# A change to a kernel

A Trainium2 kernel in raw Bass. Each change is traced through the code before it is run; then its result is given, and at the end why.

## The inputs

From the reference program:

~~~python
kernel_name = 'mk_flamingo_gated_d4_seqx_r8_870fe3'
~~~

The reference program's inputs, by name, type and shape:

~~~text
x: float32 [64, 128, 128]
ctx_1024: float32 [64, 120, 128]
mask_1x1xSxS2_ik1: int32 [1, 1, 128, 120]
g_xattn: float32 [4]
g_ffn: float32 [4]
L0_xattn_Wq: float32 [8, 8]
L0_xattn_Wk: float32 [8, 8]
L0_xattn_Wv: float32 [8, 8]
L0_xattn_Wo: float32 [128, 128]
L0_xattn_bo: float32 [128]
L0_ffn_rW1: float32 [64, 128]
L0_ffn_rb1: float32 [64]
L0_ffn_ln_g: float32 [64]
L0_ffn_ln_b: float32 [64]
L0_ffn_rW2: float32 [8, 64]
L0_ffn_rb2: float32 [8]
L0_ffn_qW: float32 [8, 128, 128]
L0_ffn_qb: float32 [8, 128]
L0_ffn_kW: float32 [8, 128, 128]
L0_ffn_kb: float32 [8, 128]
L0_ffn_vW: float32 [8, 128, 128]
L0_ffn_vb: float32 [8, 128]
L0_ffn_oW: float32 [8, 128, 128]
L0_ffn_ob: float32 [8, 128]
L1_xattn_W_out: float32 [128, 128]
L1_ffn_gate_w: float32 [128, 32]
L1_ffn_gate_b: float32 [32]
L1_ffn_w1: float32 [32, 128, 512]
L1_ffn_b1: float32 [32, 512]
L1_ffn_w2: float32 [32, 512, 128]
L1_ffn_b2: float32 [32, 128]
L2_xattn_Wq: float32 [128, 128]
L2_xattn_Wk: float32 [128, 128]
L2_xattn_Wv: float32 [128, 128]
L2_xattn_Wo: float32 [128, 128]
L2_ffn_gate_w: float32 [128, 8]
L2_ffn_w1: float32 [8, 128, 512]
L2_ffn_w2: float32 [8, 512, 128]
L3_xattn_w_sim: float32 [384]
L3_xattn_b_sim: float32 [1]
L3_xattn_W_qv: float32 [512, 128]
L3_xattn_b_qv: float32 [128]
L3_ffn_Win: float32 [128, 64]
L3_ffn_bin_: float32 [64]
L3_ffn_W1: float32 [64, 16]
L3_ffn_b1: float32 [64, 16]
L3_ffn_W2: float32 [64, 16]
L3_ffn_b2: float32 [64]
L3_ffn_Wout: float32 [64, 128]
L3_ffn_bout: float32 [128]
~~~

## The kernel

This version passes the check below. Parts that the changes do not touch are left out, as marked.

~~~python
from contextlib import ExitStack
import concourse.bass as bass
from concourse import mybir
F32 = mybir.dt.float32
F16 = mybir.dt.float16
BF16 = mybir.dt.bfloat16
U32 = mybir.dt.uint32
ALU = mybir.AluOpType
ACT = mybir.ActivationFunctionType
AX = mybir.AxisListType
P = 128
B = 64
S = 128
D = 128
NC = 120
T = B * S
HEADS = 16
HD = D // HEADS
# ... lines 19 to 23 left out
EPS = 1e-5
# ... lines 25 to 27 left out
TILE = 64
KROWS = TERMS * 2 * HD
MAXROW = KROWS
def strided(ap, offset, dims):
    return bass.AP(tensor=ap.tensor, offset=offset, ap=dims)
STAGES = ('x0', 'f0', 'x1', 'f1', 'x2', 'f2', 'x3', 'f3')
class Core:
    def __init__(self, nc, ctx):
        self.nc, self.ctx, self.names, self.numbers = nc, ctx, {}, set()
        sb = self.sb
        self.x = sb("x", [P, B, D])
        self.xnT = sb("xnT", [P, B * S])
        self.ctxT = sb("ctxT", [P, B * NC])
# ... lines 41 to 46 stand in the diff
        self.mlp_in = sb("mlp_in", [P, M3])
        self.mlp_w = sb("mlp_w", [P, 3 * I3 + 2 + D])
        self.mlp_bias = sb("mlp_bias", [P, D])
    def sb(self, name, shape, dt=F32, ctx=None):
        return (ctx or self.ctx).enter_context(self.nc.sbuf_tensor(self.unique(name), shape, dt))
    def ps(self, name, shape, ctx, dt=F32):
        return ctx.enter_context(self.nc.psum_tensor(self.unique(name), shape, dt))
# ... lines 54 to 56 left out
    def sem(self, name, ctx):
        s = ctx.enter_context(self.nc.semaphore(name))
        self.numbers.add(s.num)
        return s
# ... lines 61 to 63 left out
def load_inputs(nc, core, inp):
    x, ident = core.x, core.ident
    GB = 4
    steps = B // GB
    with ExitStack() as ctx:
# ... lines 69 to 75 stand in the diff
            @block.sync
            def _(sp):
                sp.dma_start(gates[:, 0:4], inp["g_xattn"].partition_broadcast(P)).then_inc(s_g, 16)
                sp.dma_start(gates[:, 4:8], inp["g_ffn"].partition_broadcast(P)).then_inc(s_g, 16)
                xv = inp["x"].rearrange("b s d -> s b d")
                sp.sem_inc(s_tr, 2)
                with sp.Fori(0, steps // 2) as it:
                    for par in range(2):
                        g = it * 2 + par
# ... lines 85 to 92 stand in the diff
                pool.wait_ge(s_zero, 1)
                pool.affine_select(out=ident[:, :], in_=ident[:, :], compare_op=ALU.not_equal, fill=1.0, base=0,
                                   pattern=[[-1, P]], channel_multiplier=1).then_inc(s_ident, 1)
                pool.wait_ge(s_ident, 1)
                pool.tensor_copy(core.ident_bf[:, :], ident[:, :]).then_inc(s_ident, 1)
                pool.wait_ge(s_ident, 2)
            @block.tensor
            def _(pe):
                pe.wait_ge(s_ident, 1)
                pe.sem_inc(s_out, 2)
# ... lines 103 to 111 left out
            def _(act):
                act.wait_ge(s_g, 32)
                act.activation(core.tanh_g[:, :], gates[:, :], ACT.Tanh).then_inc(s_g, 1)
                act.wait_ge(s_g, 33)
                with act.Fori(0, steps // 2) as it:
                    for par in range(2):
                        g = it * 2 + par
                        act.wait_ge(s_tr, g + 3)
                        act.activation(core.ctxT[:, bass.ds(g * (GB * NC), GB * NC)], pc[par][:, :],
                                       ACT.Copy).then_inc(s_out, 1)
                act.wait_ge(s_out, steps + 2)
def layernorm_transpose(nc, core, name, rows=None):
    x = core.x
    GB = 4
    steps = B // GB
# ... lines 127 to 133 stand in the diff
        KEEP = 2 if rows is None else PER
        xn = [core.sb(f"xn{i}", [P, GB, D], ctx=ctx) for i in range(KEEP)]
        pT = [core.ps(f"pT{i}", [P, GB * S], ctx) for i in range(2)]
        s_st, s_ar, s_std, s_rstd, s_xn_dve, s_xn_act, s_tr, s_out = (
            core.sem(f"{name}_{n}", ctx) for n in ("st", "ar", "std", "rstd", "xn_dve", "xn_act", "tr", "out"))
        s_row = [core.sem(f"{name}_row{i}", ctx) for i in range(KEEP)]
        with nc.Block() as block:
            @block.sync
            def _(sp):
                if rows is not None:
                    for s in s_row:
                        sp.sem_inc(s, 16)
# ... lines 146 to 220 left out
            def _(act):
# ... lines 222 to 225 left out
                def take(g, par):
                    act.wait_ge(s_tr, g + 3)
                    act.activation(core.xnT[:, bass.ds(g * (GB * S), GB * S)], pT[par][:, :],
                                   ACT.Copy).then_inc(s_out, 1)
                def apply(part):
                    act.wait_ge(s_rstd, part * 5 + 5)
                    for k in range(PER):
# ... lines 233 to 236 left out
                        for j in range(2, GB):
                            b = g * GB + j
                            ins = act.activation(xn[k % KEEP][:, j, :], x[:, b, :], ACT.Identity,
                                                 bias=shift[:, bass.ds(b, 1)], scale=core.rstd[:, bass.ds(b, 1)])
                        ins.then_inc(s_xn_act, 1)
                        if not isinstance(g, int) or g > 0:
                            take(g - 1, (k - 1) % 2)
                root(0)
                root(1)
                apply(0)
                with act.Fori(1, PARTS - 1) as part:
                    root(part + 1)
                    apply(part)
# ... lines 250 to 255 stand in the diff
        with nc.Block() as block:
            @block.sync
            def _(sp):
                ov = out.rearrange("b s d -> s b d")
                for g in range(4):
                    sp.dma_start(ov[:, 16 * g:16 * g + 16, :], core.x[:, 16 * g:16 * g + 16, :]).then_inc(s_st, 16)
                sp.wait_ge(s_st, 64)
def head_attention(nc, core, name, wq, wk, wv, wo, scale, mask=None, ctx_keys=True, experts=1, gate=None, coef=None,
# ... lines 264 to 266 left out
    U = B
# ... lines 268 to 271 left out
    N = experts * U
    softmax = not sigmoid
    staged = experts > 1
    krows = KROWS + 1 if softmax and mask is None else KROWS
    x, ident = core.x, core.ident
    with ExitStack() as ctx:
        def sb(n, shape, dt=F32):
            return core.sb(f"{name}_{n}", shape, dt, ctx)
        def sem(n):
            return core.sem(f"{name}_{n}", ctx)
# ... lines 282 to 318 left out
        s_const, s_zero, s_clear, s_ones, s_mask = (sem(n) for n in ("const", "zero", "clear", "ones", "mask"))
# ... lines 320 to 325 left out
            sem(n) for n in ("pv", "v", "score", "max", "mt", "neg", "negd", "st", "prob"))
        s_av, s_o, s_rec, s_norm, s_out, s_upd, s_bias, s_scaled = (
# ... lines 328 to 334 stand in the diff
        FREE = (s_qke, s_qlo, s_klo, s_bounce[0], s_bounce[1], s_pv, s_v, s_max, s_mt, s_neg, s_negd, s_st, s_prob, s_av, s_o,
                s_rec, s_norm, s_out, s_upd)
        def cnt(s, n):
            return n + AHEAD[id(s)]
# ... lines 339 to 370 left out
        with nc.Block() as block:
# ... lines 372 to 717 left out
            def _(dve):
# ... lines 719 to 743 left out
                def invert(u, done, n, i):
                    dve.wait_ge(s_sums[n], done * 32 + 32)
                    dve.wait_ge(s_norm, cnt(s_norm, u - 1))
                    dve.reciprocal(recip[i][:, :], sums[n][:, i, :]).then_inc(s_rec, 1)
                def update(u, k):
                    dve.wait_ge(s_out, cnt(s_out, u + 1))
                    if mask is not None:
                        dve.wait_ge(s_bias, u + 17)
# ... lines 752 to 757 stand in the diff
                        maxima(u, 0, i)
                    if live[6] and softmax:
                        n = (s.j - 6) // 2 % 2
                        invert(u - 6, s.it * 2 + (s.j - 6) // 4, n, i)
                    if s.scores and softmax:
                        maxima(u, 1, i)
                    if live[8]:
# ... lines 765 to 770 stand in the diff
        slot(i, i % unroll, lambda d, i=i: 0 <= i - d < n)
    with eng.Fori(lead // unroll, n // unroll) as it:
        for j in range(unroll):
            slot(it * unroll + j, j, lambda d: True)
# ... lines 775 to 777 left out
    def __init__(self, core, name, ctx, ahead=0):
        self.sem, self.ahead = core.sem(name, ctx), ahead
    def after(self, steps):
        return steps + self.ahead
# ... lines 782 to 785 left out
def project_tokens(nc, core, name, srcT, w, M, dst, bias=None):
    GB = 4
    steps = B // GB
# ... lines 789 to 791 left out
        rows = [core.sb(f"rows{i}", [P, GB * S], ctx=ctx) for i in range(2)]
        ps_r = [core.ps(f"ps_r{i}", [P, GB * S], ctx) for i in range(2)]
        ps_t = [core.ps(f"ps_t{i}", [P, GB * P], ctx) for i in range(2)]
        s_w = core.sem(f"{name}_w", ctx)
        s_mm, s_rows, s_tr, s_out = (Signal(core, f"{name}_{n}", ctx, a) for n, a in
                                     (("mm", 0), ("rows", 2), ("tr", 2), ("out", 2)))
        with nc.Block() as block:
            @block.sync
            def _(sp):
                start_ahead(sp, (s_rows, s_tr, s_out))
                sp.dma_start(w_sb[:, :], w).then_inc(s_w, 16)
                if bias is not None:
                    sp.dma_start(b_sb[:, :], bias).then_inc(s_w, 16)
                sp.wait_ge(s_w, 32 if bias is not None else 16)
# ... lines 806 to 834 left out
            def _(dve):
                def slot(i, j, live):
                    dve.wait_ge(s_tr.sem, s_tr.after(i + 1))
                    dve.tensor_copy(dst[:, bass.ds(i * GB, GB), :],
                                    ps_t[j][:, :].rearrange("p (b m) -> p b m", b=GB)[:, :, 0:M]).then_inc(s_out.sem, 1)
                skewed(dve, steps, 0, 2, slot)
                dve.wait_ge(s_out.sem, s_out.after(steps))
def transpose_tokens(nc, core, name, src, dstT):
    GB = 4
    steps = B // GB
# ... lines 845 to 847 left out
        s_in, s_tr, s_out = (Signal(core, f"{name}_{n}", ctx, a) for n, a in (("in", 0), ("tr", 2), ("out", 2)))
        with nc.Block() as block:
            @block.sync
            def _(sp):
                start_ahead(sp, (s_tr, s_out))
            @block.vector
            def _(dve):
                def slot(i, j, live):
                    dve.wait_ge(s_tr.sem, s_tr.after(i - 1))
                    dve.tensor_copy(tile[j][:, :, :], src[:, bass.ds(i * GB, GB), :]).then_inc(s_in.sem, 1)
                skewed(dve, steps, 0, 2, slot)
            @block.tensor
            def _(pe):
                def slot(i, j, live):
                    pe.wait_ge(s_in.sem, i + 1)
                    pe.wait_ge(s_out.sem, s_out.after(i - 1))
                    for b in range(GB):
                        mm = pe.transpose(ps_t[j][:, b * S:(b + 1) * S], tile[j][:, b, :], core.ident[:, :])
                    mm.then_inc(s_tr.sem, 1)
                skewed(pe, steps, 0, 2, slot)
            @block.scalar
            def _(act):
                def slot(i, j, live):
                    act.wait_ge(s_tr.sem, s_tr.after(i + 1))
                    act.activation(dstT[:, bass.ds(i * (GB * S), GB * S)], ps_t[j][:, :], ACT.Copy).then_inc(s_out.sem, 1)
                skewed(act, steps, 0, 2, slot)
                act.wait_ge(s_out.sem, s_out.after(steps))
def top_two(nc, core, name, logits, E, oh, w, rank=None):
# ... lines 876 to 880 left out
        tmp = core.sb("tmp", [P, B, E], ctx=ctx)
        ex = core.sb("ex", [P, B], ctx=ctx)
        s_desc, s_step, s_exp = (core.sem(f"{name}_{n}", ctx) for n in ("desc", "step", "exp"))
# ... lines 884 to 887 left out
            def _(pool):
                pool.iota(desc_i[:, :], [[-1, E]], base=E, channel_multiplier=0).then_inc(s_desc, 1)
                pool.wait_ge(s_desc, 1)
                pool.tensor_copy(desc[:, :], desc_i[:, :]).then_inc(s_desc, 1)
                pool.wait_ge(s_desc, 2)
# ... lines 893 to 895 left out
                def step(ins):
                    done[0] += 1
                    ins.then_inc(s_step, 1)
                    dve.wait_ge(s_step, done[0])
# ... lines 900 to 916 left out
            def _(act):
                act.wait_ge(s_step, 12)
                act.activation(ex[:, :], top[1][:, :], ACT.Exp).then_inc(s_exp, 1)
# ... lines 920 to 960 left out
                def _(pe):
                    pe.wait_ge(s_rows, 16 * (4 * SETS + SETS * E0 + 1))
                    for i in range(2):
                        pe.matmul(ps_row[i][:, :], one[:, :], bias_rows[:, i * 4:i * 4 + 4, :].rearrange("a e n -> a (e n)"),
                                  start=True, stop=False, skip_group_check=True)
                    for e in range(E0):
                        mm = pe.matmul(ps_row[e // 4][:, e % 4 * D:(e % 4 + 1) * D], value_bias[:, e:e + 1], out_rows[:, e, :],
                                       start=False, stop=True, skip_group_check=True)
                    mm.then_inc(s_fold, 1)
# ... lines 970 to 988 left out
                def _(pool):
                    pool.memset(mhalf[:, :], -0.5).then_inc(s_pow, 1)
                    pool.memset(one[:, :], 1.0).then_inc(s_clear, 1)
                    pool.memset(bias_steps[:, :, :], 0.0).then_inc(s_clear, 1)
                    pool.wait_ge(s_pow, 1)
                    pool.wait_ge(s_step, 7)
                    pool.tensor_tensor(rstd[:, :], tmp[0][:, :], mhalf[:, :], ALU.pow).then_inc(s_pow, 1)
                    pool.wait_ge(s_mlp, 240)
                    pool.tensor_copy(core.mlp_in[:, :], w_in_rep[:, :].rearrange("d (m i) -> d m i", i=I3)[:, :, 0])
# ... lines 998 to 1000 left out
                    def step(ins):
                        done[0] += 1
                        ins.then_inc(s_step, 1)
                        dve.wait_ge(s_step, done[0])
# ... lines 1005 to 1041 left out
        s_step = core.sem(f"{name}_step", ctx)
# ... lines 1043 to 1055 left out
def add_expert_bias(nc, core, name, by_token, bias_steps, s_diag):
    x = core.x
    TILES = B * E0 // P
    PER = P // E0
# ... lines 1060 to 1063 left out
        s_turned, s_gate, s_bias, s_add = (core.sem(f"{name}_{n}", ctx) for n in ("turned", "gate", "bias", "add"))
# ... lines 1065 to 1080 left out
            def _(act):
                act.wait_ge(s_turned, 1)
                act.activation(gate_t[:, :, :].rearrange("p m q -> p (m q)"), ps_t[:, :], ACT.Copy).then_inc(s_gate, 1)
            @block.vector
            def _(dve):
                for m in range(TILES):
                    for n in range(4):
                        dve.wait_ge(s_bias, m * 4 + n + 1)
                        xb = x[:, PER * m + 4 * n:PER * m + 4 * n + 4, :].rearrange("p b d -> p (b d)")
                        dve.tensor_tensor(xb, ps_b[n][:, :], xb, ALU.add).then_inc(s_add, 1)
                dve.wait_ge(s_add, 4 * TILES)
def context_attention(nc, core, name, w_out, scale, coef, mix=None):
    GB = 4
    steps = B // GB
    with ExitStack() as ctx:
# ... lines 1096 to 1103 left out
        by = [core.sb(f"{name}_by{i}", [P, GB], ctx=ctx) for i in range(4)]
        if mix is None:
            w_o = core.sb(f"{name}_w_o", [P, D], ctx=ctx)
        else:
# ... lines 1108 to 1112 left out
            bias = core.sb(f"{name}_bias", [P, D], ctx=ctx)
        ps_s, ps_t, ps_a, ps_o = ([core.ps(f"{name}_{n}{i}", [P, 512], ctx) for i in range(2)]
                                  for n in ("ps_s", "ps_t", "ps_a", "ps_o"))
        s_w, s_small, s_zero = (core.sem(f"{name}_{n}", ctx) for n in ("w", "small", "zero"))
        s_val = [core.sem(f"{name}_val{i}", ctx) for i in range(4)]
        s_query, s_score, s_max, s_exp, s_rec, s_pn, s_tr, s_pt, s_av, s_at, s_out, s_upd = (
# ... lines 1119 to 1124 stand in the diff
            def _(sp):
                start_ahead(sp, (s_query, s_score, s_max, s_exp, s_rec, s_pn, s_tr, s_pt, s_av, s_at, s_out, s_upd,
                                 s_xs, s_wf, s_xa))
                if mix is None:
                    sp.dma_start(w_o[:, :], w_out).then_inc(s_w, 16)
                else:
                    sp.dma_start(w_sim[:, :], mix[0]).then_inc(s_w, 16)
                    sp.dma_start(w4[:, :, :], mix[1]).then_inc(s_w, 16)
                    sp.dma_start(bias[:, :], mix[3].partition_broadcast(P)).then_inc(s_w, 16)
# ... lines 1134 to 1139 left out
                sp.wait_ge(s_w, wdma)
            @block.gpsimd
            def _(pool):
                for i in range(2):
                    pool.memset(probs[i][:, :, :], 0.0).then_inc(s_zero, 1)
                pool.wait_ge(s_zero, 2)
                def slot(i, j, live):
                    if live(2):
                        pool.wait_ge(s_out.sem, s_out.after(i - 3))
                        pool.tensor_tensor(xs[j % 2][:, :], core.xnT[:, bass.ds(i * (GB * S) - 2 * GB * S, GB * S)],
# ... lines 1150 to 1156 stand in the diff
                act.wait_ge(s_w, wdma)
                act.wait_ge(s_zero, 2)
                def slot(i, j, live):
                    p = j % 2
                    if live(0):
                        act.wait_ge(s_score.sem, s_score.after(i - 1))
                        src = core.xnT[:, bass.ds(i * (GB * S), GB * S)]
                        if mix is None:
                            ins = act.activation(query[p][:, :], src, ACT.Copy)
                        else:
                            ins = act.activation(query[p][:, :], src, ACT.Identity, bias=w_sim[:, 1:2],
                                                 scale=w_sim[:, 0:1])
# ... lines 1169 to 1235 left out
            def _(dve):
                dve.wait_ge(s_w, wdma)
                def slot(i, j, live):
# ... lines 1239 to 1247 left out
                    if live(1):
# ... lines 1249 to 1251 left out
                        if mix is None:
                            dve.wait_ge(s_upd.sem, s_upd.after(i - 4))
# ... lines 1254 to 1259 left out
                    if live(2) and mix is None:
                        dve.wait_ge(s_av.sem, s_av.after(i - 1))
                        dve.wait_ge(s_out.sem, s_out.after(i - 3))
                        dve.tensor_copy(attT[p][:, :], ps_a[p][:, :]).then_inc(s_at.sem, 1)
                    if live(3):
# ... lines 1265 to 1276 stand in the diff
                            ins = dve.scalar_tensor_tensor(w_first[p][:, b, :], w4[:, 3, :],
                                                           mix[2][:, bass.ds(i * GB + (b - 2 * GB), 1)], w4[:, 0, :],
                                                           ALU.mult, ALU.add)
                        ins.then_inc(s_wf.sem, 1)
                        dve.wait_ge(s_at.sem, s_at.after(i - 1))
                        dve.tensor_tensor(xa[p][:, :], attT[p][:, :],
                                          core.xnT[:, bass.ds(i * (GB * S) - 2 * GB * S, GB * S)], ALU.mult
                                          ).then_inc(s_xa.sem, 1)
# ... lines 1285 to 1295 stand in the diff
    with ExitStack() as ctx:
        own = core.sb("own", [P, B, 1], ctx=ctx)
        best = core.sb("best", [P, P], ctx=ctx)
        wide = nc.dram_tensor(f"{name}_wide", (B, S), F32, kind="Internal").ap()
        project_tokens(nc, core, f"{name}p", core.xnT, w1, 1, own, b_sim)
        with ExitStack() as ictx:
# ... lines 1302 to 1307 left out
            s_w, s_zero, s_tr, s_step, s_store = (core.sem(f"{name}_{n}", ictx) for n in
# ... lines 1309 to 1312 left out
                def _(sp):
                    start_ahead(sp, (s_query, s_score, s_best))
                    sp.dma_start(w[:, :], w_sim).then_inc(s_w, 16)
                    sp.wait_ge(s_w, 16)
                    sp.wait_ge(s_step, 5)
                    sp.dma_start(wide, spreadw[0:B, :]).then_inc(s_store, 16)
                    sp.wait_ge(s_store, 16)
                @block.gpsimd
                def _(pool):
                    pool.memset(best[:, :], 0.0).then_inc(s_zero, 1)
                    pool.wait_ge(s_zero, 1)
# ... lines 1324 to 1372 left out
                def _(sp):
                    start_ahead(sp, (s_prod, s_hc))
                    def slot(i, j, live):
                        sp.wait_ge(s_prod.sem, s_prod.after(i - 1))
                        src = wide[bass.ds(i * GB, GB), :].rearrange("b s -> (b s)").partition_broadcast(P)
                        sp.dma_start(rows[j][:, :], src).then_inc(s_in[j], 16)
                    skewed(sp, steps, 0, 2, slot)
                @block.gpsimd
                def _(pool):
                    def slot(i, j, live):
                        pool.wait_ge(s_in[j], i * 8 + 16 - 8 * j)
                        pool.wait_ge(s_hc.sem, s_hc.after(i - 1))
                        pool.tensor_tensor(prod[j][:, :], rows[j][:, :], core.xnT[:, bass.ds(i * (GB * S), GB * S)],
                                           ALU.mult).then_inc(s_prod.sem, 1)
                    skewed(pool, steps, 0, 2, slot)
                @block.vector
                def _(dve):
                    def slot(i, j, live):
                        dve.wait_ge(s_prod.sem, s_prod.after(i + 1))
                        dve.tensor_reduce(hc[:, bass.ds(i * GB, GB)],
                                          prod[j][:, :].rearrange("p (b s) -> p b s", b=GB), AX.X,
                                          ALU.add).then_inc(s_hc.sem, 1)
                    skewed(dve, steps, 0, 2, slot)
                    dve.wait_ge(s_hc.sem, s_hc.after(steps))
# ... lines 1397 to 1415 left out
def feature_mlps(nc, core, name, inp, coef, out):
    CHUNK, HALF = 1024, 64
    N = B * S // 2 // CHUNK
    PER = CHUNK // S
# ... lines 1420 to 1425 left out
        shift = core.sb("shift", [P, I3], ctx=ctx)
# ... lines 1427 to 1433 left out
        s_diag, s_prep, s_bias, s_s, s_hid, s_byd, s_byp, s_gsb, s_out, s_upd, s_st = (
            core.sem(f"{name}_{n}", ctx) for n in
            ("diag", "prep", "bias", "s", "hid", "byd", "byp", "gsb", "out", "upd", "st"))
# ... lines 1437 to 1559 left out
def dispatch_tables(nc, core, inp, name, E, gate_w, gate_b, tanh_g, high, low, fetch, weight, cap=None, expert=None):
    with ExitStack() as ctx:
# ... lines 1562 to 1571 left out
        before = core.sb("before", [P, P], ctx=ctx)
# ... lines 1573 to 1583 left out
        N, BANKS = B * E, B * E // 512
        ps_b = [core.ps(f"ps_b{i}", [P, 512], ctx) for i in range(BANKS)]
        ps_n = [core.ps(f"ps_n{i}", [P, 512], ctx) for i in range(BANKS)]
        s_c, s_step, s_mm = (core.sem(f"{name}t_{n}", ctx) for n in ("c", "step", "mm"))
# ... lines 1588 to 1591 left out
            def _(sp):
                sp.dma_start(before[:, :], inp["before"]).then_inc(s_c, 16)
                sp.wait_ge(s_c, READY)
            @block.gpsimd
            def _(pool):
                pool.memset(ones[:, :], 1.0).then_inc(s_c, 1)
                if expert is not None:
                    pool.iota(number_i[:, :], [[1, blocks]], base=0, channel_multiplier=0).then_inc(s_number, 1)
                    pool.wait_ge(s_number, 1)
                    pool.tensor_copy(number[:, :], number_i[:, :]).then_inc(s_number, 1)
                    pool.wait_ge(s_number, 2)
            @block.tensor
            def _(pe):
                pe.wait_ge(s_c, READY)
                pe.wait_ge(s_step, 1)
                for i in range(BANKS):
                    cols = slice(i * 512, (i + 1) * 512)
                    pe.matmul(ps_b[i][:, :], before[:, :], chosen[:, cols], start=True, stop=True).then_inc(s_mm, 1)
                    pe.matmul(ps_n[i][:, :], ones[:, :], chosen[:, cols], start=True, stop=True).then_inc(s_mm, 1)
# ... lines 1611 to 1613 left out
                def step(ins):
                    done[0] += 1
                    ins.then_inc(s_step, 1)
                    dve.wait_ge(s_step, done[0])
# ... lines 1618 to 1680 left out
    KEEP = 8
    N = 2 * B
# ... lines 1683 to 1689 left out
        ps = core.ps("ps_place", [P, 512], ctx)
        s_num, s_low, s_even, s_odd, s_mm, s_step = (
            core.sem(f"{name}_{n}", ctx) for n in ("num", "low", "even", "odd", "mm", "step"))
# ... lines 1693 to 1735 left out
def expert_mlps(nc, core, name, inp, x_rows, token, ye):
    CH, FC, HALF = ROWS1 // P, F1 // P, ROWS1 // 2
    with ExitStack() as ctx:
        rows = [[core.sb(f"rows{i}{c}", [P, D], ctx=ctx) for c in range(CH)] for i in range(2)]
        idx = [[core.sb(f"idx{i}{c}", [P, 1], U32, ctx=ctx) for c in range(CH)] for i in range(2)]
# ... lines 1741 to 1750 left out
        s_w = [core.sem(f"{name}_w{i}", ctx) for i in range(4)]
        s_in = core.swdge[0:2]
        s_idx, s_go = (core.sem(f"{name}_{n}", ctx) for n in ("idx", "go"))
        s_st = [core.sem(f"{name}_st{i}", ctx) for i in range(2)]
        s_tr, s_xT, s_h, s_gelu, s_y, s_out = (Signal(core, f"{name}_{n}", ctx, a) for n, a in (
            ("tr", 2), ("xT", 2), ("h", 8), ("gelu", 8), ("y", 4), ("out", 3)))
# ... lines 1757 to 1866 left out
def sparse_experts(nc, core, name, x_rows, token, expert, w1, w2, s_w, ye):
    GB, CH = 4, F2 // P
    steps = expert.shape[1] // GB
    with ExitStack() as ctx:
        rows = [[core.sb(f"rows{i}{c}", [P, D], ctx=ctx) for c in range(GB)] for i in range(2)]
        idx = [[core.sb(f"idx{i}{c}", [P, 1], U32, ctx=ctx) for c in range(GB)] for i in range(2)]
# ... lines 1873 to 1880 left out
        s_idx, s_go, s_w1 = (core.sem(f"{name}_{n}", ctx) for n in ("idx", "go", "w1"))
        s_st = [core.sem(f"{name}_st{i}", ctx) for i in range(2)]
        s_tr, s_xT, s_h, s_rel, s_y, s_out = (Signal(core, f"{name}_{n}", ctx, a) for n, a in (
            ("tr", 2), ("xT", 2), ("h", 8), ("rel", 8), ("y", 4), ("out", 3)))
        with nc.Block() as block:
# ... lines 1886 to 1943 left out
            def _(act):
                def slot(i, j, live):
                    p = j % 2
                    if live(1):
                        act.wait_ge(s_h.sem, s_h.after(i))
                        act.wait_ge(s_y.sem, s_y.after(i - 2))
                        for f in range(CH):
                            act.activation(hid[1 - p][:, f, :], ps_h[f][:, :], ACT.Relu).then_inc(s_rel.sem, 1)
                skewed(act, steps, 1, 2, slot)
            @block.vector
            def _(dve):
# ... lines 1955 to 1961 left out
                def slot(i, j, live):
                    p = j % 2
                    if live(0):
                        dve.wait_ge(s_h.sem, s_h.after(i - 1))
                        for c in range(GB):
                            e = dve.value_load(expert[0:1, bass.ds(i * GB + c, 1)], min_val=0, max_val=E2 - 1)
                            ins = dve.tensor_copy(w1_of[p][c][:, :], w1[:, bass.ds(e, 1), :].rearrange("p a f -> p (a f)"))
# ... lines 1969 to 1978 left out
def gather_outputs(nc, core, name, ye, fetch, weight, s_got):
    GB = 4
    steps = B // GB
    with ExitStack() as ctx:
# ... lines 1983 to 1989 stand in the diff
            def _(sp):
                start_ahead(sp, (s_upd,))
            @block.gpsimd
            def _(pool):
                def slot(i, j, live):
                    pool.wait_ge(s_idx, i + 1)
                    pool.wait_ge(s_upd.sem, s_upd.after(i - 1))
                    pool.sem_inc(s_go, 1)
# ... lines 1998 to 2004 left out
            def _(dve):
                def slot(i, j, live):
                    if live(0):
# ... lines 2008 to 2011 left out
                        for b in range(GB):
                            for k in range(2):
                                ins = dve.tensor_copy(idx[j][b][k][:, :], fetch[:, bass.ds(i * GB + b, 1), k])
                        ins.then_inc(s_idx, 1)
                    if live(1):
                        dve.wait_ge(s_got[1 - j], (i - 1 - (1 - j)) * (GB * 16) + GB * 2 * 16)
                        for k in range(2):
                            if k == 1:
                                dve.wait_ge(s_first, i)
                            for b in range(GB):
                                bb = i * GB + (b - GB)
                                xb = core.x[:, bass.ds(bb, 1), :]
# ... lines 2024 to 2031 stand in the diff
    with ExitStack() as ctx:
        token = core.sb("token", [P, blocks + 2 * ROWS1 // P], U32, ctx)
        fetch = core.sb("fetch", [P, B, 2], U32, ctx)
        weight = [core.sb(f"weight{i}", [P, B], ctx=ctx) for i in range(2)]
        with ExitStack() as fctx:
# ... lines 2037 to 2042 left out
def sparse_feed_forward(nc, core, inp, x_rows):
    blocks = 2 * T // P + E2
    ye = nc.dram_tensor("f2_ye", (blocks * P, D), F32, kind="Internal").ap()
    with ExitStack() as ctx:
# ... lines 2047 to 2050 left out
        with ExitStack() as wctx:
# ... lines 2052 to 2054 left out
            with nc.Block() as block:
                @block.sync
                def _(sp):
                    sp.dma_start(w1[:, :, :], inp["f2_w1"]).then_inc(s_w, 16)
                    sp.dma_start(w2[:, :, :, :], inp["f2_w2"]).then_inc(s_w, 16)
# ... lines 2060 to 2064 left out
            sparse_experts(nc, core, "f2", x_rows, token, expert, w1, w2, s_w, ye)
        gather_outputs(nc, core, "g2", ye, fetch, weight, core.swdge[6:8])
def program(nc, inp, out, stages):
    with ExitStack() as ctx:
        core = Core(nc, ctx)
        core.inp = inp
# ... lines 2071 to 2082 stand in the diff
                table_o = nc.dram_tensor("f0_table_o", (E0 + 1, P, D), F32, kind="Internal").ap()
                layer0_gates(nc, core, inp, gate, table_w, table_o)
                head_attention(nc, core, "f0", table_w, None, None, table_o, scale=float(HD) ** -0.5, ctx_keys=False,
                               experts=E0, gate=gate)
        core.recycle_semaphores()
        if "x1" in stages:
            layernorm_transpose(nc, core, "ln2")
            context_attention(nc, core, "x1", inp["x1_wo"], float(HD) ** -0.5, g[:, 1:2])
        if "f1" in stages:
            x_rows = nc.dram_tensor("f1_rows", (T, D), F32, kind="Internal").ap()
            layernorm_transpose(nc, core, "ln3", x_rows)
# ... lines 2094 to 2116 stand in the diff
def block_diagonal_heads(np, w):
    z = np.zeros((1, D, D), w.dtype)
# ... lines 2119 to 2225 left out
~~~

## The check

Each version is built for the chip and then run in the instruction-level simulator with its race detector on. The run must end, and the outputs must be finite and agree with the reference within bounds. A version can fail by a data race, a semaphore race, a deadlock, NaN or inf, wrong values, a read of memory that it has not written, or a refusal by the build. The simulator fills memory that was never written with NaN and refuses most reads of bytes that still belong to an earlier tile. The race detector takes semaphore waits and drains, with what follows from them, as order. Queue order serves between TensorE's matmuls and transposes, except in the row-tile case below; on another engine it does not order a compute instruction's write after an earlier compute instruction's read, whatever the distance. It also counts as data races, when nothing orders them, two engines on one PSUM bank and 32-partition quadrant, reads included; two matmuls from different row tiles of one tiling mode into one bank and quadrant; and two Pool instructions in which different Q7 cores both read or both write the same 16 partitions, the cores being counted from each operand's start partition. A wait on an engine's compute instruction covers its earlier compute instructions. Most reads of SBUF or PSUM bytes last written under another tensor's name are refused, padding included.

## Change 1, to the kernel above

~~~diff
--- before.py
+++ after.py
@@ -41,6 +41,7 @@
         self.ident = sb("ident", [P, P])
         self.ident_bf = sb("ident_bf", [P, P], BF16)
         self.tanh_g = sb("tanh_g", [P, 8])
+        self.stats = sb("stats", [P, B, 6])
         self.mean = sb("mean", [P, B])
         self.rstd = sb("rstd", [P, B])
         self.swdge = [self.sem(f"swdge{i}", ctx) for i in range(8)]
@@ -69,7 +70,8 @@
         cbuf = [core.sb(f"cbuf{i}", [NC, GB, D], ctx=ctx) for i in range(2)]
         gates = core.sb("gates", [P, 8], ctx=ctx)
         pc = [core.ps(f"pc{i}", [P, GB * NC], ctx) for i in range(2)]
-        s_x, s_g, s_zero, s_ident = (core.sem(n, ctx) for n in ("li_x", "li_g", "li_zero", "li_ident"))
+        s_g, s_zero, s_ident, s_moments = (core.sem(n, ctx) for n in ("li_g", "li_zero", "li_ident", "li_moments"))
+        s_x = [core.sem(f"li_x{i}", ctx) for i in range(2)]
         s_ctx = [core.sem(f"li_ctx{i}", ctx) for i in range(2)]
         s_tr, s_out = (core.sem(n, ctx) for n in ("li_tr", "li_out"))
         with nc.Block() as block:
@@ -85,8 +87,18 @@
                         sp.wait_ge(s_tr, g + 1)
                         sp.dma_start(cbuf[par][:, :, :], inp["ctx_1024"][bass.ds(g * GB, GB), :, :]
                                      .rearrange("b s d -> s b d")).then_inc(s_ctx[par], 16)
-                        sp.dma_start(x[:, bass.ds(g * GB, GB), :], xv[:, bass.ds(g * GB, GB), :]).then_inc(s_x, 16)
-                sp.wait_ge(s_x, 16 * steps)
+                        sp.dma_start(x[:, bass.ds(g * GB, GB), :], xv[:, bass.ds(g * GB, GB), :]).then_inc(s_x[par], 16)
+                for par in range(2):
+                    sp.wait_ge(s_x[par], 8 * steps)
+            @block.vector
+            def _(dve):
+                with dve.Fori(0, steps // 2) as it:
+                    for par in range(2):
+                        g = it * 2 + par
+                        dve.wait_ge(s_x[par], it * 16 + 16)
+                        for j in range(GB):
+                            dve.bn_stats(core.stats[:, g * GB + j, :], x[:, g * GB + j, :]).then_inc(s_moments, 1)
+                dve.wait_ge(s_moments, B)
             @block.gpsimd
             def _(pool):
                 pool.memset(ident[:, :], 0.0).then_inc(s_zero, 1)
@@ -127,7 +139,7 @@
     PARTS = 4
     N, PER = B // PARTS, steps // PARTS
     with ExitStack() as ctx:
-        stats = core.sb("stats", [P, B, 6], ctx=ctx)
+        stats = core.stats
         tmp = [core.sb(f"ln_tmp{i}", [P, B], ctx=ctx) for i in range(3)]
         std = core.sb("ln_std", [P, B], ctx=ctx)
         shift = core.sb("ln_shift", [P, B], ctx=ctx)
@@ -250,6 +262,115 @@
                 apply(PARTS - 1)
                 take(steps - 1, (steps - 1) % 2)
                 act.wait_ge(s_out, steps + 2)
+def normalise_transpose(nc, core, name, rows=None):
+    x, stats, mean, rstd = core.x, core.stats, core.mean, core.rstd
+    GB, KEEP, OWN = 4, 4, 3
+    steps = B // GB
+    turns = steps // KEEP
+    with ExitStack() as ctx:
+        tmp = [core.sb(f"nt_tmp{i}", [P, B], ctx=ctx) for i in range(3)]
+        std = core.sb("nt_std", [P, B], ctx=ctx)
+        shift = core.sb("nt_shift", [P, B], ctx=ctx)
+        xn = [core.sb(f"xn{i}", [P, GB, D], ctx=ctx) for i in range(KEEP)]
+        pT = [core.ps(f"pT{i}", [P, GB * S], ctx) for i in range(2)]
+        s_step, s_var, s_std, s_shift, s_xn_dve, s_xn_act, s_tr, s_out = (
+            core.sem(f"{name}_{n}", ctx) for n in ("step", "var", "std", "shift", "xn_dve", "xn_act", "tr", "out"))
+        s_row = [core.sem(f"{name}_row{i}", ctx) for i in range(KEEP)]
+        with nc.Block() as block:
+            @block.sync
+            def _(sp):
+                if rows is not None:
+                    for s in s_row:
+                        sp.sem_inc(s, 16)
+                    with sp.Fori(0, turns) as turn:
+                        for k in range(KEEP):
+                            g = turn * KEEP + k
+                            sp.wait_ge(s_xn_dve, g + 1)
+                            sp.wait_ge(s_xn_act, g + 1)
+                            sp.dma_start(rows[bass.ds(g * (GB * S), GB * S), :].rearrange("(b s) d -> s b d", b=GB),
+                                         xn[k][:, :, :]).then_inc(s_row[k], 16)
+                    for s in s_row:
+                        sp.wait_ge(s, 16 * turns + 16)
+            @block.vector
+            def _(dve):
+                done = [0]
+                def step(ins):
+                    done[0] += 1
+                    ins.then_inc(s_step, 1)
+                def finished():
+                    dve.wait_ge(s_step, done[0])
+                dve.sem_inc(s_tr, KEEP)
+                me, mo, t = stats[:, :, 1], stats[:, :, 4], [v[:, :] for v in tmp]
+                step(dve.tensor_tensor(t[1], me, mo, ALU.subtract))
+                step(dve.tensor_tensor(t[2], stats[:, :, 2], stats[:, :, 5], ALU.add))
+                step(dve.tensor_tensor(t[0], me, mo, ALU.add))
+                finished()
+                step(dve.scalar_tensor_tensor(t[1], t[1], 0.25, t[1], ALU.mult, ALU.mult))
+                step(dve.tensor_scalar(t[2], t[2], 1.0 / D, EPS, ALU.mult, ALU.add))
+                finished()
+                dve.tensor_tensor(t[1], t[1], t[2], ALU.add).then_inc(s_var, 1)
+                step(dve.tensor_scalar(mean[:, :], t[0], 0.5, None, ALU.mult))
+                dve.wait_ge(s_std, 1)
+                step(dve.reciprocal(rstd[:, :], std[:, :]))
+                finished()
+                step(dve.scalar_tensor_tensor(t[2], rstd[:, :], -0.5, rstd[:, :], ALU.mult, ALU.mult))
+                finished()
+                dve.wait_ge(s_var, 1)
+                step(dve.tensor_tensor(t[2], t[2], t[1], ALU.mult))
+                finished()
+                step(dve.scalar_tensor_tensor(rstd[:, :], t[2], 1.5, rstd[:, :], ALU.add, ALU.mult))
+                finished()
+                dve.scalar_tensor_tensor(shift[:, :], mean[:, :], -1.0, rstd[:, :], ALU.mult, ALU.mult).then_inc(s_shift, 1)
+                with dve.Fori(0, turns) as turn:
+                    for k in range(KEEP):
+                        g = turn * KEEP + k
+                        dve.wait_ge(s_tr, g + 1)
+                        if rows is not None:
+                            dve.wait_ge(s_row[k], turn * 16 + 16)
+                        for j in range(OWN):
+                            b = g * GB + j
+                            ins = dve.tensor_scalar(xn[k][:, j, :], x[:, b, :], mean[:, bass.ds(b, 1)],
+                                                    rstd[:, bass.ds(b, 1)], ALU.subtract, ALU.mult)
+                        ins.then_inc(s_xn_dve, 1)
+            @block.tensor
+            def _(pe):
+                pe.sem_inc(s_out, 2)
+                with pe.Fori(0, turns) as turn:
+                    for k in range(KEEP):
+                        g = turn * KEEP + k
+                        pe.wait_ge(s_xn_dve, g + 1)
+                        pe.wait_ge(s_xn_act, g + 1)
+                        pe.wait_ge(s_out, g + 1)
+                        for j in range(GB):
+                            mm = pe.transpose(pT[k % 2][:, j * S:(j + 1) * S], xn[k][:, j, :], core.ident[:, :])
+                        mm.then_inc(s_tr, 1)
+            @block.scalar
+            def _(act):
+                def apply(g, k, turn):
+                    act.wait_ge(s_tr, g + 1)
+                    if rows is not None:
+                        act.wait_ge(s_row[k], turn * 16 + 16)
+                    for j in range(OWN, GB):
+                        b = g * GB + j
+                        ins = act.activation(xn[k][:, j, :], x[:, b, :], ACT.Identity, bias=shift[:, bass.ds(b, 1)],
+                                             scale=rstd[:, bass.ds(b, 1)])
+                    ins.then_inc(s_xn_act, 1)
+                def take(g, k):
+                    act.wait_ge(s_tr, g + KEEP + 1)
+                    act.activation(core.xnT[:, bass.ds(g * (GB * S), GB * S)], pT[k % 2][:, :], ACT.Copy).then_inc(s_out, 1)
+                act.wait_ge(s_var, 1)
+                act.activation(std[:, :], tmp[1][:, :], ACT.Sqrt).then_inc(s_std, 1)
+                act.wait_ge(s_shift, 1)
+                for k in range(KEEP):
+                    apply(k, k, 0)
+                    if k > 0:
+                        take(k - 1, k - 1)
+                with act.Fori(1, turns) as turn:
+                    for k in range(KEEP):
+                        apply(turn * KEEP + k, k, turn)
+                        take(turn * KEEP + k - 1, (k - 1) % 2)
+                take(steps - 1, 1)
+                act.wait_ge(s_out, steps + 2)
 def store_output(nc, core, out):
     with ExitStack() as ctx:
         s_st = core.sem("so_store", ctx)
@@ -328,7 +449,7 @@
             sem(n) for n in ("av", "o", "rec", "norm", "out", "upd", "bias", "scaled"))
         s_sums = [sem(f"sums{i}") for i in range(2)]
         s_vals = [sem(f"vals{i}") for i in range(2)]
-        s_turn, s_blank = sem("turn"), sem("blank")
+        s_moments, s_turn, s_blank = sem("moments"), sem("turn"), sem("blank")
         AHEAD = {id(s_qke): 2, id(s_qlo): 1, id(s_klo): 1, id(s_bounce[0]): 1, id(s_bounce[1]): 1, id(s_pv): 4, id(s_v): 6, id(s_max): 2,
                  id(s_mt): 2, id(s_neg): 1, id(s_negd): 1, id(s_st): 32, id(s_prob): 9, id(s_av): 8,
                  id(s_o): 4, id(s_rec): 3, id(s_norm): 4, id(s_out): 4, id(s_upd): 8}
@@ -752,6 +873,9 @@
                     xb = x[:, k, :]
                     by = gate[:, bass.ds(u, 1)] if gate is not None else coef
                     dve.scalar_tensor_tensor(xb, ps_out, by, xb, ALU.mult, ALU.add).then_inc(s_upd, 1)
+                    if not staged:
+                        dve.wait_ge(s_upd, cnt(s_upd, u + 1))
+                        dve.bn_stats(core.stats[:, k, :], xb).then_inc(s_moments, 1)
                 def slot(s):
                     u, i, live = s.u, s.odd, s.live
                     if s.scores and softmax:
@@ -765,6 +889,8 @@
                         update(u - 8, s.k)
                 steps(dve, slot)
                 dve.wait_ge(s_upd, cnt(s_upd, N))
+                if not staged:
+                    dve.wait_ge(s_moments, N)
 def skewed(eng, n, depth, unroll, slot):
     lead = -(-depth // unroll) * unroll
     for i in range(lead):
@@ -1119,6 +1245,7 @@
             Signal(core, f"{name}_{n}", ctx, 4) for n in
             ("query", "score", "max", "exp", "rec", "pn", "tr", "pt", "av", "at", "out", "upd"))
         s_xs, s_wf, s_xa = (Signal(core, f"{name}_{n}", ctx, 4) for n in ("xs", "wf", "xa"))
+        s_scaled, s_bias, s_moments = (core.sem(f"{name}_{n}", ctx) for n in ("scaled", "bias", "moments"))
         wdma = 16 * (1 if mix is None else 3)
         with nc.Block() as block:
             @block.sync
@@ -1150,7 +1277,14 @@
                                            probs_zero(), ALU.add).then_inc(s_xs.sem, 1)
                 def probs_zero():
                     return strided(probs[0][:, :, :], NC, [[GB * P, P], [0, GB * S // 8], [1, 8]])
+                    if live(0):
+                        xb = core.x[:, bass.ds(i * GB, GB), :] if not isinstance(i, int) else core.x[:, i * GB:i * GB + GB, :]
+                        pool.tensor_tensor(xb, xb, bias[:, :].unsqueeze(1).to_broadcast([P, GB, D]), ALU.add
+                                           ).then_inc(s_bias, 1)
                 if mix is not None:
+                    pool.wait_ge(s_w, wdma)
+                    pool.tensor_scalar(bias[:, :], bias[:, :], coef, None, ALU.mult).then_inc(s_scaled, 1)
+                    pool.wait_ge(s_scaled, 1)
                     skewed(pool, steps, 2, 4, slot)
             @block.scalar
             def _(act):
@@ -1265,12 +1399,19 @@
                         dve.wait_ge(s_out.sem, s_out.after(i - 2))
                         if mix is None:
                             dve.wait_ge(s_pn.sem, s_pn.after(i - 2))
+                        else:
+                            dve.wait_ge(s_bias, i - 2)
                         for b in range(GB):
                             xb = core.x[:, bass.ds(i * GB + (b - 3 * GB), 1), :]
                             ins = dve.scalar_tensor_tensor(xb, ps_o[1 - p][:, b * D:(b + 1) * D].unsqueeze(1),
                                                            by[(j - 3) % 4][:, b:b + 1] if mix is None else coef, xb,
                                                            ALU.mult, ALU.add)
                         ins.then_inc(s_upd.sem, 1)
+                        if mix is not None:
+                            dve.wait_ge(s_upd.sem, s_upd.after(i - 2))
+                            for b in range(GB):
+                                bb = i * GB + (b - 3 * GB)
+                                dve.bn_stats(core.stats[:, bb, :], core.x[:, bb, :]).then_inc(s_moments, 1)
                     if live(2) and mix is not None:
                         dve.wait_ge(s_out.sem, s_out.after(i - 3))
                         for b in range(GB):
@@ -1285,11 +1426,7 @@
                 skewed(dve, steps, 3, 4, slot)
                 dve.wait_ge(s_upd.sem, s_upd.after(steps))
                 if mix is not None:
-                    dve.tensor_scalar(bias[:, :], bias[:, :], coef, None, ALU.mult).then_inc(s_upd.sem, 1)
-                    dve.wait_ge(s_upd.sem, s_upd.after(steps + 1))
-                    dve.tensor_tensor(core.x[:, :, :], core.x[:, :, :],
-                                      bias[:, :].unsqueeze(1).to_broadcast([P, B, D]), ALU.add).then_inc(s_upd.sem, 1)
-                    dve.wait_ge(s_upd.sem, s_upd.after(steps + 2))
+                    dve.wait_ge(s_moments, B)
 def best_token_context(nc, core, name, w_sim, w1, b_sim, hc):
     GB = 4
     steps = B // GB
@@ -1983,7 +2120,7 @@
         y = [[[core.sb(f"ga_y{i}{b}{k}", [P, D], ctx=ctx) for k in range(2)] for b in range(GB)] for i in range(2)]
         idx = [[[core.sb(f"ga_idx{i}{b}{k}", [P, 1], U32, ctx=ctx) for k in range(2)] for b in range(GB)]
                for i in range(2)]
-        s_idx, s_first, s_go = (core.sem(f"{name}_{n}", ctx) for n in ("idx", "first", "go"))
+        s_idx, s_first, s_go, s_moments = (core.sem(f"{name}_{n}", ctx) for n in ("idx", "first", "go", "moments"))
         s_upd = Signal(core, f"{name}_upd", ctx, 3)
         with nc.Block() as block:
             @block.sync
@@ -2024,8 +2161,12 @@
                                 ins = dve.scalar_tensor_tensor(xb, y[1 - j][b][k][:, :].unsqueeze(1),
                                                                weight[k][:, bass.ds(bb, 1)], xb, ALU.mult, ALU.add)
                             ins.then_inc(s_first if k == 0 else s_upd.sem, 1)
+                        dve.wait_ge(s_upd.sem, s_upd.after(i))
+                        for b in range(GB):
+                            bb = i * GB + (b - GB)
+                            dve.bn_stats(core.stats[:, bb, :], core.x[:, bb, :]).then_inc(s_moments, 1)
                 skewed(dve, steps, 1, 2, slot)
-                dve.wait_ge(s_upd.sem, s_upd.after(steps))
+                dve.wait_ge(s_moments, B)
 def routed_experts(nc, core, inp, x_rows):
     ye = nc.dram_tensor("f1_ye", (E1 * ROWS1, D), F32, kind="Internal").ap()
     blocks = E1 * ROWS1 // P
@@ -2071,12 +2212,12 @@
         load_inputs(nc, core, inp)
         g = core.tanh_g
         if "x0" in stages:
-            layernorm_transpose(nc, core, "ln0")
+            normalise_transpose(nc, core, "ln0")
             head_attention(nc, core, "x0", inp["x0_wq"], inp["x0_wk"], inp["x0_wv"], inp["x0_wo"],
                            scale=float(D) ** -0.5, mask=inp["mask"], coef=g[:, 0:1])
         core.recycle_semaphores()
         if "f0" in stages:
-            layernorm_transpose(nc, core, "ln1")
+            normalise_transpose(nc, core, "ln1")
             with ExitStack() as fctx:
                 gate = core.sb("gate0", [P, B * E0], ctx=fctx)
                 table_w = nc.dram_tensor("f0_table_w", (E0 + 1, P, 3 * D + 2), F32, kind="Internal").ap()
@@ -2094,23 +2235,23 @@
             routed_experts(nc, core, inp, x_rows)
         core.recycle_semaphores()
         if "x2" in stages:
-            layernorm_transpose(nc, core, "ln4")
+            normalise_transpose(nc, core, "ln4")
             head_attention(nc, core, "x2", inp["x2_wq"], inp["x2_wk"], inp["x2_wv"], inp["x2_wo"],
                            scale=float(HD) ** -0.5, coef=g[:, 2:3], sigmoid=True)
         if "f2" in stages:
             x_rows = nc.dram_tensor("f2_rows", (T, D), F32, kind="Internal").ap()
-            layernorm_transpose(nc, core, "ln5", x_rows)
+            normalise_transpose(nc, core, "ln5", x_rows)
             sparse_feed_forward(nc, core, inp, x_rows)
         core.recycle_semaphores()
         if "x3" in stages:
-            layernorm_transpose(nc, core, "ln6")
+            normalise_transpose(nc, core, "ln6")
             with ExitStack() as fctx:
                 hc = core.sb("hc", [P, B], ctx=fctx)
                 best_token_context(nc, core, "x3b", inp["x3_w_sim"], inp["x3_w1"], inp["x3_b_sim"], hc)
                 context_attention(nc, core, "x3", None, 1.0, g[:, 3:4],
                                   mix=(inp["x3_w_sim"], inp["x3_w4"], hc, inp["x3_b"]))
         if "f3" in stages:
-            layernorm_transpose(nc, core, "ln7")
+            normalise_transpose(nc, core, "ln7")
             feature_mlps(nc, core, "f3", inp, g[:, 7:8], out)
         else:
             store_output(nc, core, out)
~~~

### Trace

1. The hunks in order.
 - Core: a persistent `stats` [P, 64, 6] fp32, 1536 bytes per partition.
 - load_inputs: `s_x` becomes two semaphores, and a vector block runs bn_stats on x.
 - layernorm_transpose: takes `core.stats`.
 - normalise_transpose: new; four `xn` slots, two PSUM tiles, eight counting semaphores and four row semaphores.
 - head_attention: `s_moments`, with bn_stats after an unstaged update.
 - context_attention: three semaphores, the bias add meant for Pool, a DVE wait on `s_bias`, bn_stats, and the old tail bias add removed.
 - gather_outputs: bn_stats and a final wait on `s_moments`.
 - program: ln0, ln1, ln4, ln5, ln6 and ln7 call the new function.

2. load_inputs. There are 16 steps, and sp issues x for group g on `s_x[par]` after `sp.wait_ge(s_tr, g + 1)`, with `sp.sem_inc(s_tr, 2)` ahead. DVE waits `s_x[par], it * 16 + 16`. Totals: eight DMAs per semaphore give 128, and `8 * steps` is 128. bn_stats increments come to 64, equal to B.
 Can two DMAs on one semaphore be in flight at once? Group 2 needs s_tr at 3, which by the numbering is the transposes of ctx group 0. Those depend on `s_ctx[0]`; no printed line makes sp wait for x group 0. So x groups 0 and 2 may both be in flight on `s_x[0]`. The Trainium skill's DMA page says completion is not FIFO per issuing engine, and that two in-flight DMAs sharing a semaphore can satisfy the earlier wait with mixed increments. The DVE wait for 16 is therefore not proof that group 0 landed. This is a possible semaphore race, dependent on x group 0 lagging until ctx group 0's transfer and transposes are done. The PE lines are left out, so the gate rests on the numbering. It stays open as a possible fault.

3. normalise_transpose, the arithmetic. For 128 columns in even and odd halves, t1 = me - mo, t2 = M2 sum, t0 = me + mo. After the wait, t1 = 0.25·t1², t2 = t2/128 + eps, then t1 + t2 is variance plus eps. sqrt, reciprocal and r·(1.5 - 0.5·r²·v) follow. The formula is right if fields 1, 2, 4 and 5 are mean and M2 of each half.
 Is t[2] rewritten before its earlier reader ends? `finished()` after the reciprocal waits a later DVE instruction, which covers the add that reads t[2]. t[1] is read again after `dve.wait_ge(s_var, 1)`. ACT reads tmp[1] after s_var, and nothing writes it later. `shift` carries s_shift, and ACT waits for it; mean and rstd are covered by the same wait.

4. normalise_transpose, the pipeline. DVE adds 4 to s_tr. Group 0 needs 1; group 4 needs 5, the first PE increment, so xn[0] is free; group 15 needs 16, the transposes of group 11. PE needs s_out at g + 1 with 2 ahead: group 2 needs 3, the evacuation of group 0. `take(g)` waits g + 5, the transposes of group g. ACT order is apply(0), apply(1), take(0), ..., apply(4), take(3), ..., take(15), with no cycle: apply(4) needs only transposes 0. The final s_out is 18 = steps + 2. Tiles of [P, 512] fp32 are one bank each, and PE and ACT alternate under these waits. With rows, turn 1 needs s_row at 32, the store of turn 0; the next store on that slot follows the new writes, so only one is in flight. This function holds.

5. Who writes stats before each new reader? ln0: load_inputs. ln1: unstaged x0. ln4: f1's gather_outputs, with the routed_experts tail left out. ln5: x2. ln6: f2's gather. ln7: x3 with mix. ln2 and ln3 keep the old function, which is handed the same tensor; most of its body is left out.

6. head_attention. The update increments s_upd, then `dve.wait_ge(s_upd, cnt(s_upd, u + 1))` gives 9 for u = 0 with 8 ahead, so the write to x has completed before bn_stats reads it. The end waits for N = 64 moments. With a mask, `s_bias` is waited for before the update, hence before the statistics. Nothing printed breaks it.

7. gather_outputs. At i = 1, s_upd starts at 3 and gains 1, and `s_upd.after(1)` is 4. bb is 0..3. At i = 16, bb is 60..63. Moments total 64. The final wait on moments comes after each s_upd wait, so the dropped wait is covered.

8. context_attention with mix, Pool side. Which function holds the new bias add? The lines, with their indentation, are:
 `def slot(i, j, live):` / `if live(2):` / ... `probs_zero(), ALU.add).then_inc(s_xs.sem, 1)`, then `def probs_zero():` / `return strided(probs[0]...)`, and directly beneath, at the indentation of that `return`, the added `if live(0):`. The block therefore belongs to the body of `probs_zero`, after its `return`. It is never executed. Python raises nothing for it either: `live` and `i` are names looked up only on execution.
 So `slot` on Pool emits only the xs instruction, and `.then_inc(s_bias, 1)` is never emitted. Is there another increment of this function's `s_bias`? It is created in this change as `{name}_bias`, and the only printed increment is the dead one; the scaled bias increments `s_scaled`. The left-out lines predate the name.

9. context_attention, DVE side. `skewed(dve, steps, 3, 4, slot)` has lead 4. For i = 0, 1, 2, `live(3)` is false. For i = 3, `live(3)` holds, mix is set, and `dve.wait_ge(s_bias, i - 2)` waits for 1. The semaphore stands at 0 and stays there. DVE stops at that slot; no s_upd of group 0 follows, and `s_moments` in x3 never moves. The Block's DVE stream can never finish. A middle trip, i = 8, would need 6, and the last, i = 18, would need 16; none is reached.
 Could the x3 path be skipped? `program` calls context_attention with a mix whenever "x3" is in stages, and STAGES contains it.

10. The remaining lines there. bn_stats follows `s_upd.after(i - 2)`: at i = 3 that is 4 + 1, the first update. The scaling of bias on Pool waits for `s_w`, and Pool then waits for `s_scaled`; its operands are in SBUF only, so Pool can reach them. The removed tail add was the only other path for the bias; it is moot behind the stop.

11. Weighing. Two faults stand. The one in load_inputs is earlier in the program but needs x transfers to overlap and the detector to count it, and part of its gate is left out. The one in x3 holds on every schedule: a wait for 1 on a semaphore that no emitted instruction raises. The forecast is that the run hangs in the x3 context attention, with the shared `s_x[par]` as the next likeliest cause of failure.

Verdict before the run: it deadlocks (chance of passing: 2 in 100).

### Result

The version failed with a semaphore race.

~~~text
SemaphoreRace: SP (I-82) increments semaphore 112:li_x0 from 16 to 32 and is not ordered after DVE (I-25265)'s wait for it >= 16, which can be met by SP (I-82) (incremented it to 16) and also by this update: on hardware the wait may pass after either.
~~~

## Trying a fix

Step 2 found it: I-82, SP's x load, takes 112:li_x0 from 16 to 32, unordered after DVE I-25265's wait for 16 or the load that wait counts. Order between same-parity loads is needed. Steps 8 and 9 hold too, so the bias add moves into `slot`.

~~~diff
--- before.py
+++ after.py
@@ -88,4 +88,5 @@
                         sp.dma_start(cbuf[par][:, :, :], inp["ctx_1024"][bass.ds(g * GB, GB), :, :]
                                      .rearrange("b s d -> s b d")).then_inc(s_ctx[par], 16)
+                        sp.wait_ge(s_x[par], it * 16)
                         sp.dma_start(x[:, bass.ds(g * GB, GB), :], xv[:, bass.ds(g * GB, GB), :]).then_inc(s_x[par], 16)
                 for par in range(2):
@@ -1276,10 +1277,10 @@
                         pool.tensor_tensor(xs[j % 2][:, :], core.xnT[:, bass.ds(i * (GB * S) - 2 * GB * S, GB * S)],
                                            probs_zero(), ALU.add).then_inc(s_xs.sem, 1)
-                def probs_zero():
-                    return strided(probs[0][:, :, :], NC, [[GB * P, P], [0, GB * S // 8], [1, 8]])
                     if live(0):
                         xb = core.x[:, bass.ds(i * GB, GB), :] if not isinstance(i, int) else core.x[:, i * GB:i * GB + GB, :]
                         pool.tensor_tensor(xb, xb, bias[:, :].unsqueeze(1).to_broadcast([P, GB, D]), ALU.add
                                            ).then_inc(s_bias, 1)
+                def probs_zero():
+                    return strided(probs[0][:, :, :], NC, [[GB * P, P], [0, GB * S // 8], [1, 8]])
                 if mix is not None:
                     pool.wait_ge(s_w, wdma)
~~~

Before load `it` on a parity, SP waits for the `it` earlier ones, so each later increment follows those that DVE counted. The first wait is for 0. In x3, Pool adds bias to group i and raises `s_bias` to i + 1; DVE slot i needs i - 2, reaching 16 at i = 18, without a cycle. No storage is added. The remaining risk is a fault in left-out lines or in the newly emitted Pool add. Chance of passing: 85 in 100.

The patched version passed the check.

The pass confirms both hunks together; neither was tested alone, and the patched version was not run on a chip. The load patch cures the fault: at most one x load per parity is in flight. It gives up overlap between same-parity x loads, and SP's stall also holds back the ctx loads queued behind it. The move in x3 keeps the bias add on Pool. No further place to mend shows in the printed code.

## Why change 1 failed

The rule is in the message: a wait for a count must not be reachable by an unordered later update. Such an update is safe when ordered after the wait, or after the increments that the wait counted. The earlier kernel was protected because its one `s_x` was waited for only at the full `16 * steps`, which needs every increment.

The second fault has its own rule: a wait needs an increment that is emitted, and lines after a `return` emit nothing. Its hang was never run.

A chip could be harmed by the first: the Trainium skill's DMA page says that with two DMAs in flight on one semaphore, early engine completions of the second can fill the count, so bn_stats could read x not yet landed.

The trace in hindsight. Step 2 reached the pair but left it open as "a possible semaphore race, dependent on x group 0 lagging", and step 11 ranked it below the hang. The check judges order, not timing, so a lag is not needed.

Step 2 also left the gate resting on PE lines that are left out. The printed code settled one way to order the loads: DVE's only increment in that block is `.then_inc(s_moments, 1)`, a name new in this change, and the only wait on that name is DVE's own `dve.wait_ge(s_moments, B)`. So no other engine could be ordered after DVE's wait. The other way, order after the earlier load's completion, could come from a wait on `s_x[par]` before the next load. SP's printed loop had none, and the unchanged left-out lines are unlikely to hold one, since `s_x` became a list only in this change.

Load_inputs also comes first in the program, ahead of x3. Steps 8 and 9 read the second fault rightly from the code.

To carry over. When a change adds an engine that waits for partial counts on a DMA semaphore reused across loop trips, check that the next DMA on that semaphore is ordered, directly or through other engines' waits, either after the completion of the DMAs that the wait counts or after this engine's wait. Treat a missing edge as a fault of order, not of timing.
